# A change to a kernel

A Trainium2 kernel in raw Bass. Each change is traced through the code before it is run; then its result is given, and at the end why.

## The inputs

From the reference program:

~~~python
kernel_name = 'mk_prb_d2_jaxref_r8_40acb0'
~~~

The reference program's inputs, by name, type and shape:

~~~text
L0_attn_x: float32 [4, 512, 128]
L0_attn_W_disp: float32 [128, 256]
L0_attn_W_val: float32 [128, 128]
L0_attn_rel_pos_emb: float32 [64, 16]
L0_attn_W_strain: float32 [16, 16]
L0_attn_W_pos: float32 [16, 16]
L0_attn_W_bond: float32 [16, 1]
L0_attn_W_dmg: float32 [16, 16]
L0_attn_b_dmg: float32 [16]
L0_attn_W_dmg_out: float32 [16, 1]
L0_attn_b_dmg_out: float32 [1]
L0_attn_W_cproj: float32 [128, 128]
L0_ffn_scale: float32 [128]
L0_ffn_gate_w: float32 [16, 128]
L0_ffn_gate_b: float32 [16]
L0_ffn_mlp1_w: float32 [16, 256, 128]
L0_ffn_mlp1_b: float32 [16, 256]
L0_ffn_mlp2_w: float32 [16, 128, 128]
L0_ffn_mlp2_b: float32 [16, 128]
L1_attn_w_qkv: float32 [128, 384]
L1_attn_w_out: float32 [128, 128]
L1_ffn_rw1: float32 [128, 512]
L1_ffn_rb1: float32 [512]
L1_ffn_rw2: float32 [512, 8]
L1_ffn_rb2: float32 [8]
L1_ffn_W1: float32 [8, 128, 512]
L1_ffn_b1: float32 [8, 512]
L1_ffn_W2: float32 [8, 512, 128]
L1_ffn_b2: float32 [8, 128]
~~~

## The kernel

This version passes the check below. Parts that the changes do not touch are left out, as marked.

~~~python
from contextlib import ExitStack
import concourse.bass as bass
from concourse import mybir
F32 = mybir.dt.float32
F32R = mybir.dt.float32r
I32 = mybir.dt.int32
U32 = mybir.dt.uint32
BF16 = mybir.dt.bfloat16
ALU = mybir.AluOpType
ACT = mybir.ActivationFunctionType
AX = mybir.AxisListType
P = 128
B, T, C = 4, 512, 128
NT = T // P
TT = B * NT
H0, BD, HS = 16, 16, 8
WIN = 64
G = 2
HG = H0 // G
PAD = WIN - 1
TP = PAD + T + 1
JQ = WIN // 4
NG = 8
ORDER = (1, 0, 2, 3)
E0, K0, I0 = 16, 4, 128
LIMIT, ALPHA = 7.0, 1.702
H1, HD = 16, 8
HQ = 4
HP = H1 // 2
E1, K1, FF = 8, 2, 512
FQ = FF // P
TILES = B * T * K1 // P + E1 - 1
# ... lines 33 to 39 stand in the diff
PE_ITEMS = (1, 2, 4, 6, 7)
AFTER_PE = (2, 7)
NPE = len(PE_ITEMS)
SCALE1 = float(C) ** -0.5
class Count:
    def __init__(self, sem):
        self.sem, self.n = sem, 0
    def inc(self, instruction, by=1):
        instruction.then_inc(self.sem, by)
        self.n += by
        return self.n
def chain_of(engine, count):
    def link(instruction):
        engine.wait_ge(count.sem, count.inc(instruction))
    return link
def dram_rows(tensor, offset, dims):
    return bass.AP(tensor=tensor.tensor, offset=tensor.offset + offset, ap=dims)
def build(nc, t_in, out):
    ctx = ExitStack()
    with ctx:
        def sb(name, shape, dt=F32, where=ctx):
            return where.enter_context(nc.sbuf_tensor(name, shape, dt))
        def psum(name, shape, where=ctx):
            return where.enter_context(nc.psum_tensor(name, shape, F32))
        def sem(name):
            return ctx.enter_context(nc.semaphore(name))
        ident = sb("ident", [P, P])
        ACC = sb("ACC", [P, TT, C])
        nhalf = sb("nhalf", [P, TT])
        stats = sb("stats", [P, TT, 6])
        mv = sb("mv", [P, TT, 2])
        rstd = sb("rstd", [P, TT])
        attT = sb("attT", [P, G, 2, T])
        wcp = sb("wcp", [P, G, C])
        route = sb("route", [P, TT, E0])
        b2r = sb("b2r", [E0, C])
        d_zero = sem("d_zero")
        carried = (attT, wcp, route, b2r, d_zero, [])
        with ExitStack() as l0:
            first_layer(nc, t_in, l0, sb, psum, sem, ident, ACC, nhalf, stats, mv, rstd, carried)
        with ExitStack() as l1:
            second_layer(nc, t_in, out, l1, sb, psum, sem, ident, ACC, nhalf, stats, mv, rstd, carried)
def top_k_route(v, link, scores, route, m8, gt, eq, c0, c1, small, n_exp, k, exp_ready, exp_done):
    n = scores.shape[1]
    for t in range(n):
        last = v.max(m8[:, t, :], scores[:, t, :])
    link(last)
    full = [P, n, n_exp]
    kth = m8[:, :, k - 1:k].to_broadcast(full)
    v.tensor_tensor(gt[:], scores[:], kth, ALU.is_gt)
    link(v.tensor_tensor(eq[:], scores[:], kth, ALU.is_equal))
    v.tensor_reduce(small[:, 0, :], gt[:], AX.X, ALU.add)
    src, dst = eq, c0
    step = 1
    while step < n_exp:
        v.tensor_copy(dst[:, :, 0:step], src[:, :, 0:step])
        link(v.tensor_tensor(dst[:, :, step:], src[:, :, step:], src[:, :, :n_exp - step], ALU.add))
        src, dst = dst, (c1 if dst is c0 else c0)
        step *= 2
    link(v.tensor_scalar(small[:, 1, :], small[:, 0, :], -1.0, float(k), ALU.mult, ALU.add))
    need = small[:, 1, :].unsqueeze(2).to_broadcast(full)
    link(v.tensor_tensor(dst[:], src[:], need, ALU.is_le))
    link(v.tensor_tensor(dst[:], dst[:], eq[:], ALU.mult))
    link(v.tensor_tensor(gt[:], gt[:], dst[:], ALU.add))
    v.tensor_tensor(route[:], scores[:], m8[:, :, 0:1].to_broadcast(full), ALU.subtract).then_inc(exp_ready, 1)
    v.wait_ge(exp_done, 1)
    link(v.tensor_tensor(route[:], route[:], gt[:], ALU.mult))
    link(v.tensor_reduce(small[:, 0, :], route[:], AX.X, ALU.add))
    link(v.reciprocal(small[:, 1, :], small[:, 0, :]))
    return v.tensor_tensor(route[:], route[:], small[:, 1, :].unsqueeze(2).to_broadcast(full), ALU.mult)
def first_layer(nc, t_in, l0, sb, psum, sem, ident, ACC, nhalf, stats, mv, rstd, carried):
    x = t_in["L0_attn_x"].rearrange("b t c -> (b t) c").rearrange("(n p) c -> p n c", p=P)
    attT, wcp, route, b2r, d_zero, _ = carried
    xnT = sb("xnT", [P, B, TP], F32, l0)
    tT = sb("tT", [P, B, T], F32, l0)
    w1T = sb("w1T", [P, E0, I0], F32, l0)
    w2T = sb("w2T", [P, E0, C], F32, l0)
    b1T = sb("b1T", [P, E0], F32, l0)
    wad = sb("wad", [P, G, 2, P], F32, l0)
    PT = sb("PT", [P, WIN], F32, l0)
# ... lines 120 to 130 left out
        sem(n) for n in ("ad_pe", "ad_sb", "d_parts", "part1", "rest1", "part2", "part3", "ds_zero"))
    d_attn_w, d_gate_w, d_mlp_w = sem("d_attn_w"), sem("d_gate_w"), sem("d_mlp_w")
    xs = nc.dram_tensor("xs", [ROWS, C], F32, kind="Internal").ap()
    carried[-1].append(xs)
    band = nc.dram_tensor("band", [NT, P, 32 * P], F32, kind="Internal").ap()
    with ExitStack() as su:
# ... lines 137 to 216 left out
        def _(pool):
# ... lines 218 to 241 left out
            for hh in range(4):
                last = pool.memset(lones[:, hh, 8 * hh:8 * hh + 8], 1.0)
# ... lines 244 to 399 left out
        sem(n) for n in ("w1_staged", "h_ready", "xg_ready", "sig_ready", "s_ready", "y_ready", "y_used"))
# ... lines 401 to 405 left out
        sem(n) for n in ("band_pe", "band_act", "band_dve", "vw_pe", "vw_sb", "nd_pe", "rc_ready", "att_ready"))
    vp_zero, side_pe, side_sb = sem("vp_zero"), sem("side_pe"), sem("side_sb")
    for g in range(G):
        with ExitStack() as lp:
# ... lines 410 to 457 left out
            def _(v):
                def item(n, j, t0):
                    slot = n % RING
                    v.wait_ge(items_reduced, N0 + j + 1)
                    for s, extra in ((0, PT[:, bass.ds(j, 1)]), (1, bdmg[:, 0:1])):
                        if s == 0 or n not in PE_ITEMS:
                            ins = v.scalar_tensor_tensor(out=ring[:, slot, s, :, t0:T], in0=AD[:, s, :, bass.ds(j + t0, T - t0)],
# ... lines 465 to 480 left out
                def combine(c, it, u):
                    v.wait_ge(y_ready, u + 1)
                    for i in range(4):
                        a = ACC[:, 4 * c + i, :]
                        ins = v.scalar_tensor_tensor(out=a, in0=PY[:, i, :], scalar=route[:, 4 * c + i, bass.ds(HG * g + it, 1)],
                                                     in1=a, op0=ALU.mult, op1=ALU.add)
                    ins.then_inc(y_used, 1)
                def body(it, t0, t0_next):
# ... lines 489 to 495 left out
                    combine(0, it, u)
# ... lines 497 to 500 left out
                    combine(1, it, u + 1)
# ... lines 502 to 506 left out
                    combine(2, it, u + 2)
# ... lines 508 to 510 left out
                    combine(3, it, u + 3)
# ... lines 512 to 524 left out
            def _(act):
                def gelu(n, it, t0, between=None):
                    j, slot = 8 * it + n, n % RING
                    act.wait_ge(strain_ready, N0 + j + 1)
                    if n not in PE_ITEMS:
                        tiles = ring[:, slot, :, :, t0:T]
# ... lines 531 to 533 left out
                    tiles = ring[:, slot, 0, :, t0:T]
# ... lines 535 to 537 left out
                    act.activation(ring[:, slot, 1, 0:2, t0:T], SD[:, :, t0:T], ACT.Gelu, bias=bdmg[:, 0:1]).then_inc(sd_taken, 1)
# ... lines 539 to 543 left out
                    act.activation(ring[:, slot, 1, 2:4, t0:T], SD[:, :, t0:T], ACT.Gelu, bias=bdmg[:, 0:1]).then_inc(gelu_done, 1)
# ... lines 545 to 572 left out
            def _(pe):
                def reduce(n, j, q, t0):
                    slot, par = n % RING, (n // 4) % 2
# ... lines 576 to 578 left out
                    for s in range(2):
                        for b in range(B):
                            mm = pe.matmul(LG[32 * b:32 * b + 32, par, s, t0:T], lred[:, s, n % 4, :], ring[:, slot, s, b, t0:T],
                                           start=(n % 4 == 0), stop=(n % 4 == 3))
                    mm.then_inc(items_reduced, 1)
                def strain(n, it, half, t0):
                    if half:
                        pe.wait_ge(sd_taken, NPE * (D0 + it) + PE_ITEMS.index(n) + 1)
                    elif n in AFTER_PE:
# ... lines 588 to 641 left out
        with ExitStack() as sm:
# ... lines 643 to 685 left out
            def _(v):
# ... lines 687 to 702 left out
                def divide(k):
                    m, ti = M0 + k, ORDER[k]
                    v.wait_ge(nd_pe, m + 1)
                    v.reciprocal(rc[:], summed(k)[:, 0:2, :]).then_inc(rc_ready, 1)
# ... lines 707 to 720 left out
            def _(act):
# ... lines 722 to 727 left out
                def side(i):
# ... lines 729 to 731 left out
                    elif i % 2 == 0:
                        act.wait_ge(side_pe, i + 1)
                        act.copy(rtT[:], WB[0:E0, 2]).then_inc(side_sb, 1)
                def values(k):
                    m, par = M0 + k, k % 2
                    act.wait_ge(vw_pe, m + 1)
                    if k >= 2:
                        act.wait_ge(nd_pe, m - 1)
                    for hh in range(4):
                        ins = act.copy(vp[:, par, :, hh:HG:4, 8 * hh:8 * hh + 8],
                                       VW.rearrange("p (n h e) -> p n h e", n=8, e=HS)[:, :, hh:HG:4, :])
                    ins.then_inc(vw_sb, 1)
# ... lines 744 to 752 left out
                values(0)
                for k in range(NT):
                    turn(k)
                    side(2 * k)
                    if k + 1 < NT:
                        values(k + 1)
                    side(2 * k + 1)
            @block.tensor
            def _(pe):
# ... lines 762 to 784 left out
                def values(k):
                    m, ti = M0 + k, ORDER[k]
                    pe.wait_ge(vw_sb, m)
                    for n in range(8):
                        b, s = n // 2, 2 * ti + n % 2
                        mm = pe.matmul(VW[:, 64 * n:64 * n + 64], xnT[:, b, 64 * s:64 * s + P],
                                       wval[:, 64 * g:64 * g + 64], start=True, stop=True)
                    mm.then_inc(vw_pe, 1)
# ... lines 793 to 802 left out
                def gather(k):
# ... lines 804 to 810 left out
                    for bb in range(2):
                        for hh in range(4):
                            for t4 in range(4):
                                b, qd = 2 * bb + t4 // 2, t4 % 2
                                n = HG * b + 4 * qd + hh
                                pe.matmul(acc[32 * t4:32 * t4 + 32, bb, :], lones[:, hh, :], wtT[:, n, :],
                                          start=(hh == 0), stop=(hh == 3))
                    for bb in range(2):
                        for h in range(2):
                            for hh in range(4):
                                for t4 in range(4):
                                    b, qd = 2 * bb + t4 // 2, t4 % 2
                                    n = HG * b + 4 * qd + hh
                                    mm = pe.matmul(acc[32 * t4:32 * t4 + 32, 2 + bb, 64 * h:64 * h + 64],
                                                   vp[:, par, 2 * b + h, 4 * qd + hh, :], wtT[:, n, 64 * h:64 * h + 64],
                                                   start=(hh == 0), stop=(hh == 3))
# ... lines 827 to 830 left out
                values(0)
                pe.wait_ge(zs_ready, M0 + NT)
                for k in range(NT):
                    turn(k)
                    side(2 * k)
                    if k + 1 < NT:
                        values(k + 1)
                    gather(k)
                    side(2 * k + 1)
def second_layer(nc, t_in, out, l1, sb, psum, sem, ident, ACC, nhalf, stats, mv, rstd, carried):
# ... lines 841 to 847 left out
    NX = sb("NX", [P, NT, HQ, 4, 32], F32, l1)
    wq = sb("wq", [P, HQ, 4, 4, 8], F32, l1)
    wk = sb("wk", [P, HQ, 4, 4, 8], F32, l1)
    wv = sb("wv", [P, C], F32, l1)
    wo = sb("wo", [P, HQ, C], F32, l1)
# ... lines 853 to 878 left out
    with ExitStack() as su:
# ... lines 880 to 904 left out
        def _(sp):
            with nc.allow_non_contiguous_dma(reason="small weights"):
# ... lines 907 to 915 left out
                wout = t_in["L1_attn_w_out"].rearrange("(q h e) n -> h e q n", q=HQ, e=HD)
                for hh in range(4):
                    sp.dma_start(wo[32 * hh:32 * hh + HD, :, :], wout[hh]).then_inc(d_w[2], 16)
            sp.wait_ge(d_w[2], 80)
        @block.gpsimd
        def _(pool):
# ... lines 922 to 959 left out
            for q in range(HQ):
# ... lines 961 to 1005 left out
            act.wait_ge(b_sb, 1)
            for i in range(16):
                a, b = i % 4, i // 4
                act.wait_ge(hr_pe, i + 1)
                act.activation(HR[:, a, b, :], S[2 + i % 6][:, :], ACT.Relu, bias=rb1c[:, a:a + 1]).then_inc(hr_sb, 1)
            act.wait_ge(sc_pe, 1)
            act.copy(scT[:], S[1][:, :]).then_inc(sT_sb, 1)
            act.wait_ge(exp_ready, 1)
            act.activation(gate[:], gate[:], ACT.Exp).then_inc(exp_done, 1)
        @block.tensor
        def _(pe):
            def turn(b):
                pe.wait_ge(xn_ready, b + 1)
                for i in range(NT):
                    last = pe.transpose(S[b][:, P * i:P * i + P], XN[:, NT * b + i, :], ident[:])
                last.then_inc(xT_pe, 1)
            for b in range(B):
                r = 64 * (b % 2)
                for i in range(NT):
                    o = S[4 + b][:, P * i:P * i + P]
                    for g in range(G):
                        last = pe.matmul(o, attT[r:r + 64, g, b // 2, P * i:P * i + P], wcp[r:r + 64, g, :],
                                         start=(g == 0), stop=(g == G - 1))
                last.then_inc(cp_pe, 1)
                if b >= 2:
                    turn(b - 2)
            turn(B - 2)
            turn(B - 1)
            pe.wait_ge(xT_sb, B)
            pe.wait_ge(d_w[0], 16 * 7)
            pe.transpose(S[1][:, 0:E1 * FQ], b1r[:], ident[0:E1 * FQ, 0:E1 * FQ])
            pe.transpose(S[1][:, 64:64 + FQ], rb1r[:], ident[0:FQ, 0:FQ]).then_inc(b_pe, 1)
            for i in range(16):
                a, b = i % 4, i // 4
                if i >= 6:
                    pe.wait_ge(hr_sb, i - 5)
                pe.matmul(S[2 + i % 6][:, :], rw1[:, P * a:P * a + P], xT[:, b, :], start=True, stop=True).then_inc(hr_pe, 1)
            pe.wait_ge(hr_sb, 16)
            pe.wait_ge(b_sb, 1)
            pe.wait_ge(d_w[2], 80)
            for a in range(FQ):
                for b in range(B):
                    last = pe.matmul(S[1][32 * b:32 * b + 32, :], rw2[:, a, :], HR[:, a, b, :], start=(a == 0), stop=(a == FQ - 1))
            last.then_inc(sc_pe, 1)
            pe.wait_ge(sT_sb, 1)
            for n in range(NT):
                last = pe.transpose(S[0][:, P * n:P * n + P], scT[:, P * n:P * n + P], ident[:])
            last.then_inc(sT_pe, 1)
            pe.wait_ge(gate_ready, 1)
            for i in range(4):
                if i >= 2:
                    pe.wait_ge(gt_sb, i - 1)
                for n in range(4):
                    last = pe.transpose(S[2 + i % 2][0:E1, P * n:P * n + P], gate[:, 4 * i + n, :], ident[:])
                last.then_inc(gt_pe, 1)
            pe.wait_ge(gt_sb, 4)
            for i in range(4):
                if i >= 2:
                    pe.wait_ge(b2_sb, i - 1)
                for n in range(4):
                    last = pe.matmul(S[2 + i % 2][:, P * n:P * n + P], gateT[:, 4 * i + n, :], b2r1[:], start=True, stop=True)
                last.then_inc(b2_pe, 1)
    KS = sb("KS", [P, 2, HQ, T], F32R, l1)
    QS = sb("QS", [P, 2, HQ, T], F32R, l1)
    hi0 = sb("hi0", [P, 2, T], F32, l1)
    MX = sb("MX", [P, NT, HQ, 4], F32, l1)
    EX = sb("EX", [P, 2, 4, NT, T], F32, l1)
    ND = sb("ND", [P, 2, T], F32, l1)
    AT = attT[:].rearrange("p g b t -> p (g b) t")
    HB = sb("HB", [P, 2, FQ, P], F32, l1)
    w1s = sb("w1s", [P, AHEAD, FF], F32, l1)
    w2s = sb("w2s", [P, AHEAD, FQ, C], F32, l1)
    xl = sb("xl", [P, 2, 4, C], F32, l1)
    xsT = sb("xsT", [P, 2, 4, P], F32, l1)
    yo = sb("yo", [P, 2, 4, C], F32, l1)
    hi = (hi0[:], yo[:].rearrange("p a n c -> p (a n c)").rearrange("p (n t) -> p n t", n=2))
    yg = (XN, xT[:].rearrange("p b (n c) -> p (b n) c", c=C))
    SS = psum("SS", [P, 2, 2, T], l1)
    PHh = psum("PHh", [P, 2, 4, P], l1)
    PYy = psum("PYy", [P, 4, C], l1)
    PN = psum("PN", [P, T], l1)
    block = l1.enter_context(nc.Block())
    NQ = B * HQ
    front = ["q0", "q1", "k0", "k1", "v"] + [f"s{p}.{t}" for p in range(HP) for t in range(NT)] + ["t0", "t1"]
    def back_of(stage):
        names = []
# ... lines 1092 to 1106 stand in the diff
        for n in range(steps[s]):
            both = len(fronts[s]) > 0 and len(backs[s]) > 0
            for k, tasks in ((0, fronts[s]), (1, backs[s])):
                if n < len(tasks):
                    slot = k if both else n % 2
                    place[tasks[n]] = (slot, used[slot])
                    used[slot] += 1
    def slot_of(b, name):
# ... lines 1115 to 1123 stand in the diff
    d_w1, d_w2 = [sem(f"d_w1_{n}") for n in range(AHEAD)], [sem(f"d_w2_{n}") for n in range(AHEAD)]
    d_xl, d_yo = [sem("d_xl0"), sem("d_xl1")], [sem("d_yo0"), sem("d_yo1")]
    ph_ready, ph_done, y_pe, y_out, combined = (sem(n) for n in ("ph_ready", "ph_done", "y_pe", "y_out", "combined"))
    s_disp = Count(sem("s_disp"))
    pieces = []
    for tile in range(TILES):
        if tile % 4 == 0:
            pieces.append(("x", tile // 4))
        pieces.append(("h", tile))
        if tile >= 1:
            pieces.append(("y", tile - 1))
    pieces.append(("y", TILES - 1))
    bank_use = {piece: n for n, piece in enumerate(x for x in pieces if x[0] != "y")}
    tiles_of = [min(4, TILES - 4 * n) for n in range(GROUPS)]
    first_step = START_STEP + steps[0]
    offset = [sum(steps[:s]) for s in range(STAGES)]
    def part(s, n):
        i = offset[s] + n - first_step
        return pieces[i:i + 1] if 0 <= i < len(pieces) else []
    def filled_by(engine, b, name):
        engine.wait_ge(filled[slot_of(b, name)], use_of(b, name) + 1)
    def emptied(engine, b, name):
        engine.wait_ge(freed[slot_of(b, name)], use_of(b, name) + 1)
    @block.sync
    def _(sp):
        def load(n):
            if n >= 2:
                sp.wait_ge(ph_ready, bank_use["x", n - 2] + 1)
            sp.dma_start(xl[:, n % 2, :, :], xs[4 * P * n:4 * P * n + 4 * P, :].rearrange("(n p) c -> p n c", p=P)).then_inc(d_xl[n % 2], 16)
        def store(n):
            sp.wait_ge(y_out, n + 1)
            sp.dma_start(ys[4 * P * n:4 * P * n + 4 * P, :].rearrange("(n p) c -> p n c", p=P), yo[:, n % 2, :, :]).then_inc(d_yo[n % 2], 16)
        def weights(n):
            s = n % AHEAD
            e = sp.value_load(owneri[0:1, n:n + 1], min_val=0, max_val=E1 - 1)
            if n >= AHEAD:
                sp.wait_ge(ph_ready, bank_use["h", n - AHEAD] + 1)
            sp.dma_start(w1s[:, s, :], t_in["L1_ffn_W1"][bass.ds(e, 1), :, :].rearrange("o k f -> k (o f)")).then_inc(d_w1[s], 16)
            if n >= AHEAD:
                sp.wait_ge(y_pe, n - AHEAD + 1)
            sp.dma_start(w2s[:, s, :, :], t_in["L1_ffn_W2"][bass.ds(e, 1), :, :].rearrange("o (a p) c -> p (o a) c", p=P)).then_inc(d_w2[s], 16)
        sp.wait_ge(table_ready, 1)
        for n in range(AHEAD):
            weights(n)
        sp.wait_ge(d_scatter, 16 * TT * K1)
        load(0)
        load(1)
        for kind, n in pieces:
            if kind == "x" and n + 2 < GROUPS:
                load(n + 2)
            if kind == "y":
                if n + AHEAD < TILES:
                    weights(n + AHEAD)
                if n == TILES - 1 or n % 4 == 3:
                    store(n // 4)
        for b in range(B):
            sp.wait_ge(combined, b + 1)
            sp.dma_start(outd[:, NT * b:NT * b + NT, :], ACC[:, NT * b:NT * b + NT, :]).then_inc(d_done, 16)
        sp.wait_ge(d_done, 16 * B)
    @block.gpsimd
    def _(pool):
        pool.sem_inc(nd_copied, 1)
        pool.sem_inc(at_ready, 2)
        pool.wait_ge(slots_ready, 1)
        for t in range(TT):
            for k in range(K1):
                pool.indirect_dma_start(xs[:, :], bass.IndirectOffsetOnAxis(ap=sloti[:, k, t:t + 1], axis=0), XN[:, t, :], None,
                                        bounds_check=ROWS - 1, oob_is_err=True).then_inc(d_scatter, 16)
        pool.wait_ge(d_scatter, 16 * TT * K1)
        filled_by(pool, B - 1, "v")
        for n in range(2):
            pool.wait_ge(d_yo[n], 16 * ((GROUPS + 1 - n) // 2))
        for t in range(TT):
            for k in range(K1):
                pool.indirect_dma_start(yg[k][:, t, :], None, ys[:, :], bass.IndirectOffsetOnAxis(ap=sloti[:, k, t:t + 1], axis=0),
                                        bounds_check=ROWS - 1, oob_is_err=True).then_inc(d_gather[t // NT], 16)
    @block.tensor
    def _(pe):
        def fill(b, name):
            if use_of(b, name):
                pe.wait_ge(freed[slot_of(b, name)], use_of(b, name))
            return SS[:, slot_of(b, name), :, :]
        def experts(todo):
            for kind, n in todo:
                if kind == "y":
                    g = n // 4
                    pe.wait_ge(ph_done, bank_use["h", n] + 1)
                    pe.wait_ge(d_w2[n % AHEAD], 16 * (n // AHEAD + 1))
                    if n % 4 == 0 and g:
                        pe.wait_ge(y_out, g)
                    for a in range(FQ):
                        mm = pe.matmul(PYy[:, n % 4, :], HB[:, n % 2, a, :], w2s[:, n % AHEAD, a, :],
                                       start=(a == 0), stop=(a == FQ - 1))
                    mm.then_inc(y_pe, 1)
                    continue
                s = bank_use[kind, n]
                if s >= 2:
                    pe.wait_ge(ph_done, s - 1)
                if kind == "x":
                    pe.wait_ge(d_xl[n % 2], 16 * (n // 2 + 1))
                    for i in range(4):
                        mm = pe.transpose(PHh[:, s % 2, i, :], xl[:, n % 2, i, :], ident[:])
                    mm.then_inc(ph_ready, 1)
                    continue
                pe.wait_ge(ph_done, bank_use["x", n // 4] + 1)
                pe.wait_ge(d_w1[n % AHEAD], 16 * (n // AHEAD + 1))
                for a in range(FQ):
                    mm = pe.matmul(PHh[:, s % 2, a, :], w1s[:, n % AHEAD, P * a:P * a + P],
                                   xsT[:, n // 4 % 2, n % 4, :], start=True, stop=True)
                mm.then_inc(ph_ready, 1)
        def project(b, name):
            w = wq if name[0] == "q" else wk
            bank = fill(b, name)
            for n in range(2):
                mm = pe.matmul(bank[:, n, :], w[:, 2 * int(name[1]) + n].rearrange("p h s d -> p (h s d)"), xT[:, b, :], start=True, stop=True)
            mm.then_inc(filled[slot_of(b, name)], 1)
        def project_v(b):
            bank = fill(b, "v")
            for i in range(NT):
                mm = pe.matmul(bank[:, 0, P * i:P * i + P], xT[:, b, P * i:P * i + P], wv[:], start=True, stop=True)
            mm.then_inc(filled[slot_of(b, "v")], 1)
        def scores(b, name):
            p, t = int(name[1]), int(name[3])
            q = p // 2
            rows, cols = (QS, KS) if name[0] == "s" else (KS, QS)
            if name == "s0.0":
                emptied(pe, b, "k0")
                emptied(pe, b, "k1")
            if name == "e0.0":
                emptied(pe, b, "t0")
                emptied(pe, b, "t1")
            bank = fill(b, name)
            for n in range(2):
                r = 64 * (p % 2) + 32 * n
                mm = pe.matmul(bank[:, n, :], rows[r:r + 32, b % 2, q, P * t:P * t + P], cols[r:r + 32, b % 2, q, :], start=True, stop=True)
            mm.then_inc(filled[slot_of(b, name)], 1)
        def maxima_turn(b, name):
            i = int(name[1])
            if i == 0:
                pe.wait_ge(nx_ready, b + 1)
            bank = fill(b, name)
            for n in range(2):
# ... lines 1266 to 1281 stand in the diff
            bank = fill(b, name)
            pe.wait_ge(nd_copied, HQ * b + q + 2)
            pe.matmul(bank[:, 0, :], sel[:], ND[:, q % 2, :], start=True, stop=True).then_inc(filled[slot_of(b, name)], 1)
        def project_out(b):
            pe.wait_ge(at_ready, HQ * b + HQ + 2)
            bank = fill(b, "o")
            for i in range(NT):
                for q in range(HQ):
                    mm = pe.matmul(bank[:, 0, P * i:P * i + P], AT[:, q, P * i:P * i + P], wo[:, q, :],
                                   start=(q == 0), stop=(q == HQ - 1))
            mm.then_inc(filled[slot_of(b, "o")], 1)
        pe.wait_ge(ms_ready, 2)
        counted = gt[:].rearrange("p t e -> p (t e)")
        pe.matmul(PHh[:, 0, 0, :], low[:], counted, start=True, stop=True)
        pe.matmul(PHh[:, 1, 0, :], ones[:], counted, start=True, stop=True).then_inc(counts_pe, 1)
        for s in range(STAGES):
            for n in range(steps[s]):
                if n < len(fronts[s]):
                    b, name = fronts[s][n]
                    if name == "v":
                        project_v(b)
                    elif name[0] in "qk":
                        project(b, name)
                    elif name[0] == "s":
                        scores(b, name)
                    else:
                        maxima_turn(b, name)
                if n < len(backs[s]):
                    b, name = backs[s][n]
# ... lines 1311 to 1325 stand in the diff
        def experts(todo):
            for kind, n in todo:
                if kind == "y":
                    continue
                s = bank_use[kind, n]
                if kind == "x":
                    act.wait_ge(ph_ready, s + 1)
                    act.copy(xsT[:, n % 2], PHh[:, s % 2]).then_inc(ph_done, 1)
                    continue
                if n == 0:
                    act.wait_ge(table_ready, 1)
                e = act.value_load(owneri[0:1, n:n + 1], min_val=0, max_val=E1 - 1)
                act.wait_ge(ph_ready, s + 1)
                if n >= 2:
                    act.wait_ge(y_pe, n - 1)
                for a in range(FQ):
                    ins = act.activation(HB[:, n % 2, a, :], PHh[:, s % 2, a, :], ACT.Relu,
                                         bias=b1c[:, bass.ds(e, 1), a:a + 1].rearrange("p o a -> p (o a)"))
                ins.then_inc(ph_done, 1)
        def high_part(b, name):
            filled_by(act, b, name)
            slot = slot_of(b, name)
            bias = zcol[:, 0:1] if name[0] == "q" else onesrow[:, 0:1]
            act.activation(hi[slot].bitcast(F32R), SS[:, slot, :, :], ACT.Identity, bias=bias).then_inc(hi_ready, 1)
        def copy_v(b):
            filled_by(act, b, "v")
            if b >= 2:
                act.wait_ge(nd_ready, HQ * (b - 1))
            slot = slot_of(b, "v")
            act.copy(VA[:, b % 2, :, :, 0:HD], SS[:, slot, 0, :].rearrange("p (t h e) -> p t h e", t=NT, e=HD)).then_inc(freed[slot], 1)
        def exps(b, name):
            p, t = int(name[1]), int(name[3])
            Q, hh, slot = HQ * b + p // 2, 2 * (p % 2), slot_of(b, name)
            filled_by(act, b, name)
            if Q >= 2 and hh == 0 and t == 0:
                act.wait_ge(nd_ready, Q - 1)
            act.activation(EX[:, Q % 2, hh:hh + 2, t, :], SS[:, slot, :, :], ACT.Exp, scale=SCALE1).then_inc(freed[slot], 1)
        def copy_nd(Q):
            act.wait_ge(nd_ready, Q + 1)
            act.wait_ge(at_ready, Q + 1)
            act.copy(ND[:, Q % 2, :], PN[:]).then_inc(nd_copied, 1)
        act.wait_ge(ms_ready, 2)
        for s in range(STAGES):
            for n in range(steps[s]):
                if n < len(fronts[s]):
                    b, name = fronts[s][n]
                    if name == "v":
                        copy_v(b)
                    elif name[0] in "qk":
                        high_part(b, name)
                if n < len(backs[s]):
# ... lines 1377 to 1386 stand in the diff
    def _(v):
        link = chain_of(v, s_disp)
        def dispatch():
            tot = PHh[:, 1, 0, :].rearrange("p (t e) -> p t e", t=TT)
            before = PHh[:, 0, 0, :].rearrange("p (t e) -> p t e", t=TT)
            full = [P, TT, E1]
            v.wait_ge(counts_pe, 1)
            link(v.tensor_copy(pick1[:, 0], tot))
            src, step = pick1[:, 0], 1
            for n in range(4):
                dst = cum[:, n % 2]
                v.tensor_copy(dst[:, 0:step, :], src[:, 0:step, :])
                link(v.tensor_tensor(dst[:, step:, :], src[:, step:, :], src[:, :TT - step, :], ALU.add))
                src, step = dst, 2 * step
            total = cum[:, 1, TT - 1, :]
            v.tensor_tensor(cum[:, 0], cum[:, 1], tot, ALU.subtract)
            link(v.scalar_tensor_tensor(out=above[:], in0=tick[:, 0:TT].unsqueeze(1).to_broadcast([P, E1, TT]), scalar=float(P),
                                        in1=total.unsqueeze(2).to_broadcast([P, E1, TT]), op0=ALU.mult, op1=ALU.is_lt))
            v.tensor_tensor(rank[:], cum[:, 0], before, ALU.add)
            link(v.tensor_reduce(held[:, 0, :], above[:], AX.X, ALU.add))
            src, step = held[:, 0], 1
            for n in range(3):
                dst = ends[:, n % 2]
                v.tensor_copy(dst[:, 0:step], src[:, 0:step])
                link(v.tensor_tensor(dst[:, step:], src[:, step:], src[:, :E1 - step], ALU.add))
                src, step = dst, 2 * step
            last = ends[:, 0, :]
            tiles = ROWS // P
            v.tensor_tensor(owner[:], last.unsqueeze(1).to_broadcast([P, tiles, E1]), tick[:].unsqueeze(2).to_broadcast([P, tiles, E1]), ALU.is_le)
            link(v.tensor_tensor(held[:, 1, :], last, held[:, 0, :], ALU.subtract))
            v.tensor_reduce(ownerf[:], owner[:], AX.X, ALU.add)
            link(v.scalar_tensor_tensor(out=rank[:], in0=held[:, 1, :].unsqueeze(1).to_broadcast(full), scalar=float(P), in1=rank[:],
                                        op0=ALU.mult, op1=ALU.add))
            v.tensor_scalar(owneri[:], ownerf[:], float(E1 - 1), None, ALU.min).then_inc(table_ready, 1)
            src, step = gt, 1
            for n in range(3):
                dst = pick1[:, n % 2]
                v.tensor_copy(dst[:, :, 0:step], src[:, :, 0:step])
                link(v.tensor_tensor(dst[:, :, step:], src[:, :, step:], src[:, :, :E1 - step], ALU.add))
                src, step = dst, 2 * step
            for k in range(K1):
                link(v.scalar_tensor_tensor(out=pick1[:, 1], in0=pick1[:, 0], scalar=float(k + 1), in1=gt[:], op0=ALU.is_equal, op1=ALU.mult))
                v.tensor_tensor(cum[:, 0], pick1[:, 1], rank[:], ALU.mult)
                link(v.tensor_tensor(cum[:, 1], pick1[:, 1], gate[:], ALU.mult))
                v.tensor_reduce(slotf[:, k, :], cum[:, 0], AX.X, ALU.add)
                link(v.tensor_reduce(gates[:, k, :], cum[:, 1], AX.X, ALU.add))
            v.tensor_copy(sloti[:], slotf[:]).then_inc(slots_ready, 1)
        def low_part(b, name):
            slot, i = slot_of(b, name), int(name[1])
            dst = QS if name[0] == "q" else KS
            v.wait_ge(hi_ready, 4 * b + front.index(name) + 1)
            v.scalar_tensor_tensor(out=dst[:, b % 2, 2 * i:2 * i + 2, :], in0=hi[slot],
                                   scalar=neglo[:, 0:1] if name[0] == "q" else neglo[:, 1:2],
                                   in1=SS[:, slot, :, :], op0=ALU.mult, op1=ALU.add).then_inc(freed[slot], 1)
        def maxima(b, name):
            p, t, slot = int(name[1]), int(name[3]), slot_of(b, name)
            hh = 2 * (p % 2)
            filled_by(v, b, name)
            v.tensor_reduce(MX[:, t, p // 2, hh:hh + 2], SS[:, slot, :, :], AX.X, ALU.max).then_inc(freed[slot], 1)
        def negative_maxima(b):
            for t in range(NT - 2, NT):
                emptied(v, b, f"s{HP - 1}.{t}")
            m = MX[:].rearrange("p t q h -> p (t q) h")
            nx = NX[:].rearrange("p t q h r -> p (t q) h r")
            v.tensor_scalar(nx[:, :, :, 24].bitcast(F32R), m, -1.0, None, ALU.mult).then_inc(nx_hi, 1)
            v.wait_ge(nx_hi, b + 1)
            v.scalar_tensor_tensor(out=nx[:, :, :, 25], in0=m, scalar=-1.0, in1=nx[:, :, :, 24], op0=ALU.mult,
                                   op1=ALU.subtract).then_inc(nx_ready, 1)
        def add_maxima(b, name):
            i, slot = int(name[1]), slot_of(b, name)
            filled_by(v, b, name)
            part_q = QS[:, b % 2, 2 * i:2 * i + 2, :]
            v.tensor_tensor(part_q, part_q.bitcast(F32), SS[:, slot, :, :], ALU.add).then_inc(freed[slot], 1)
        def experts(todo):
            for kind, n in todo:
                g, w = n // 4, tiles_of[n // 4] if kind == "y" else 0
                if kind == "y" and n % 4 == w - 1:
                    v.wait_ge(y_pe, n + 1)
# ... lines 1465 to 1475 stand in the diff
            filled_by(v, b, "o")
            a = ACC[:, NT * b:NT * b + NT, :].rearrange("p t c -> p (t c)")
            v.tensor_tensor(a, a, SS[:, slot, 0, :], ALU.add).then_inc(freed[slot], 1)
        def combine(b):
            v.wait_ge(d_gather[b], 16 * NT * K1)
            emptied(v, b, "o")
            for k in range(K1):
                if k:
                    link(ins)
                for t in range(NT * b, NT * b + NT):
                    a = ACC[:, t, :]
                    ins = v.scalar_tensor_tensor(out=a, in0=yg[k][:, t, :], scalar=gates[:, k, t:t + 1], in1=a, op0=ALU.mult, op1=ALU.add)
            ins.then_inc(combined, 1)
        for s in range(STAGES):
            for n in range(steps[s]):
                if n < len(fronts[s]):
                    b, name = fronts[s][n]
                    if name[0] in "qk":
                        low_part(b, name)
                    elif name[0] == "s":
                        maxima(b, name)
                        if name == f"s{HP - 1}.{NT - 1}":
                            negative_maxima(b)
                    elif name[0] == "t":
                        add_maxima(b, name)
                    if s == 0 and name == "v":
                        dispatch()
                if n < len(backs[s]):
                    b, name = backs[s][n]
# ... lines 1505 to 1514 stand in the diff
    import concourse.bacc as bacc
    from concourse.bass_utils import run_bass_kernel_spmd
    nc = bacc.Bacc("TRN2", target_bir_lowering=False, num_devices=1)
    arrays, handles = {}, {}
    for name in inputs:
        a = np.ascontiguousarray(inputs[name])
        arrays[f"in_{name}"] = a
        handles[name] = nc.dram_tensor(f"in_{name}", a.shape, mybir.dt.from_np(a.dtype), kind="ExternalInput").ap()
    out = nc.dram_tensor("out", _OUT[0], F32, kind="ExternalOutput").ap()
    build(nc, handles, out)
    return run_bass_kernel_spmd(nc, [arrays], core_ids=[0]).results[0]["out"]
~~~

## The check

Each version is built for the chip and then run in the instruction-level simulator with its race detector on. The run must end, and the outputs must be finite and agree with the reference within bounds. A version can fail by a data race, a semaphore race, a deadlock, NaN or inf, wrong values, a read of memory that it has not written, or a refusal by the build. The simulator fills memory that was never written with NaN and refuses most reads of bytes that still belong to an earlier tile. The race detector takes semaphore waits and drains, with what follows from them, as order. Queue order serves between TensorE's matmuls and transposes, except in the row-tile case below; on another engine it does not order a compute instruction's write after an earlier compute instruction's read, whatever the distance. It also counts as data races, when nothing orders them, two engines on one PSUM bank and 32-partition quadrant, reads included; two matmuls from different row tiles of one tiling mode into one bank and quadrant; and two Pool instructions in which different Q7 cores both read or both write the same 16 partitions, the cores being counted from each operand's start partition. A wait on an engine's compute instruction covers its earlier compute instructions. Most reads of SBUF or PSUM bytes last written under another tensor's name are refused, padding included.

## Change 1, to the kernel above

~~~diff
--- before.py
+++ after.py
@@ -33,7 +33,7 @@
 GROUPS = -(-TILES // 4)
 ROWS = 4 * GROUPS * P
 AHEAD = 3
-START_STEP = 12
+START_STEP = 8
 EPS = 1e-5
 MASKED = -3.0e38
 RING = 4
@@ -1092,15 +1092,15 @@
         for Q in range(HQ * (stage - 1), HQ * stage):
             for n in range(2 * NT):
                 names.append((Q // HQ, f"e{2 * (Q % HQ) + n // NT}.{n % NT}"))
-                if n == 6 and Q >= 1:
-                    names.append(((Q - 1) // HQ, f"d{(Q - 1) % HQ}"))
-                if n == 2 and Q % HQ == 1 and Q > HQ:
+                if n == 0 and Q >= 2:
+                    names.append(((Q - 2) // HQ, f"d{(Q - 2) % HQ}"))
+                if n == 6 and Q % HQ == 1 and Q > HQ:
                     names.append((Q // HQ - 1, "o"))
         return names
     STAGES = B + 1
     fronts = [[(s, name) for name in front] if s < B else [] for s in range(STAGES)]
     backs = [back_of(s) if s else [] for s in range(STAGES)]
-    backs[B] += [(B - 1, f"d{HQ - 1}"), (B - 1, "o")]
+    backs[B] += [(B - 1, f"d{HQ - 2}"), (B - 1, f"d{HQ - 1}"), (B - 1, "o")]
     steps = [max(len(fronts[s]), len(backs[s])) for s in range(STAGES)]
     place, used = {}, [0, 0]
     for s in range(STAGES):
@@ -1115,9 +1115,12 @@
         return place[b, name][0]
     def use_of(b, name):
         return place[b, name][1]
+    def group_step(b, name):
+        return HQ * b + int(name[1]) // 2, NT * (int(name[1]) % 2) + int(name[3])
+    value_steps = (0, 3, 6, 9, 12, 14, 16)
     filled = [sem("slot0_filled"), sem("slot1_filled")]
     freed = [sem("slot0_freed"), sem("slot1_freed")]
-    hi_ready, nx_hi, nx_ready = (sem(n) for n in ("hi_ready", "nx_hi", "nx_ready"))
+    hi_ready, nx_hi, nx_ready, inverted = (sem(n) for n in ("hi_ready", "nx_hi", "nx_ready", "inverted"))
     nd_ready, nd_copied, at_ready = (sem(n) for n in ("nd_ready1", "nd_copied", "at_ready"))
     counts_pe, slots_ready, table_ready = sem("counts_pe"), sem("slots_ready"), sem("table_ready")
     d_scatter, d_gather, d_done = sem("d_scatter"), [sem(f"d_gather{b}") for b in range(B)], sem("d_done")
@@ -1266,16 +1269,17 @@
                 for t in range(NT):
                     mm = pe.transpose(bank[:, n, P * t:P * t + P], NX[:, t, 2 * i + n].rearrange("p h r -> p (h r)"), ident[:])
             mm.then_inc(filled[slot_of(b, name)], 1)
-        def values(Q, t):
+        def values(Q, first, end):
             b, q = Q // HQ, Q % HQ
-            if t == 0:
+            if first == 0:
                 for i in range(NT - 2, NT):
                     emptied(pe, b, f"e{2 * q + 1}.{i}")
                 pe.wait_ge(nd_copied, Q + 1)
-            for hh in range(4):
+            for i in range(first, end):
+                t, hh = i // 4, i % 4
                 mm = pe.matmul(PN[32 * hh:32 * hh + 32, :], VA[:, b % 2, t, 4 * q + hh, :], EX[:, q % 2, hh, t, :],
                                start=(t == 0), stop=(t == NT - 1))
-            if t == NT - 1:
+            if end == 4 * NT:
                 mm.then_inc(nd_ready, 1)
         def sums(b, name):
             q = int(name[1])
@@ -1311,15 +1315,14 @@
                     if name == "o":
                         project_out(b)
                     elif name[0] == "d":
-                        if s == B and n >= len(backs[s]) - 2:
-                            for t in range(NT):
-                                values(NQ - 1, t)
+                        if (b, name) == (B - 1, f"d{HQ - 1}"):
+                            values(NQ - 1, 0, 4 * NT)
                         sums(b, name)
                     else:
                         scores(b, name)
-                        Q, i = HQ * b + int(name[1]) // 2, NT * (int(name[1]) % 2) + int(name[3])
-                        if i < NT and Q >= 1:
-                            values(Q - 1, i)
+                        Q, i = group_step(b, name)
+                        if i + 1 < len(value_steps) and Q >= 1:
+                            values(Q - 1, value_steps[i], value_steps[i + 1])
                 experts(part(s, n))
     @block.scalar
     def _(act):
@@ -1377,10 +1380,10 @@
                     b, name = backs[s][n]
                     if name[0] == "e":
                         exps(b, name)
-                        Q, i = HQ * b + int(name[1]) // 2, NT * (int(name[1]) % 2) + int(name[3])
-                        if i == NT and Q >= 1:
+                        Q, i = group_step(b, name)
+                        if i == 6 and Q >= 1:
                             copy_nd(Q - 1)
-                    elif s == B and n == len(backs[s]) - 2:
+                    elif (b, name) == (B - 1, f"d{HQ - 1}"):
                         copy_nd(NQ - 1)
                 experts(part(s, n))
     @block.vector
@@ -1465,11 +1468,19 @@
                     if g >= 2:
                         v.wait_ge(d_yo[g % 2], 16 * (g // 2))
                     v.tensor_copy(yo[:, g % 2, 0:w, :], PYy[:, 0:w, :]).then_inc(y_out, 1)
-        def normalise(b, name):
+        def take_sums(b, name):
             q, slot = int(name[1]), slot_of(b, name)
             filled_by(v, b, name)
-            v.reciprocal(AT[:, q, :], SS[:, slot, 0, :]).then_inc(freed[slot], 1)
-            emptied(v, b, name)
+            v.tensor_copy(AT[:, q, :], SS[:, slot, 0, :]).then_inc(freed[slot], 1)
+        def invert(Q, first, end):
+            b, q = Q // HQ, Q % HQ
+            if first == 0:
+                emptied(v, b, f"d{q}")
+            cols = AT[:, q, P * first:P * end]
+            v.reciprocal(cols, cols).then_inc(inverted, 1)
+        def normalise(Q, so_far):
+            q = Q % HQ
+            v.wait_ge(inverted, so_far)
             v.tensor_tensor(AT[:, q, :], ND[:, q % 2, :], AT[:, q, :], ALU.mult).then_inc(at_ready, 1)
         def add_out(b):
             slot = slot_of(b, "o")
@@ -1505,10 +1516,21 @@
                     if name == "o":
                         add_out(b)
                     elif name[0] == "d":
-                        normalise(b, name)
+                        take_sums(b, name)
+                        if b == B - 1 and int(name[1]) < HQ - 1:
+                            combine(int(name[1]))
+                        Q = HQ * b + int(name[1])
+                        if Q >= NQ - 2:
+                            invert(Q, 0, NT)
+                            normalise(Q, NT * (NQ - 2) + Q - (NQ - 2) + 1)
+                    else:
+                        Q, i = group_step(b, name)
+                        if Q >= 2 and 1 <= i <= NT:
+                            invert(Q - 2, i - 1, i)
+                        if Q >= 2 and i == NT + 1:
+                            normalise(Q - 2, NT * (Q - 1))
                 experts(part(s, n))
-        for b in range(B):
-            combine(b)
+        combine(B - 1)
 _OUT = ((B, T, C), "float32")
 def kernel(**inputs):
     import numpy as np
~~~

### Trace

1. The hunks in order.
 - `START_STEP` goes from 12 to 8, so expert pieces begin four steps earlier (PHh, PYy, xl, yo).
 - `back_of`: `d(Q-2)` now follows `n == 0` of group Q, and `o` follows `n == 6` of groups with `Q % HQ == 1`. The tail of `backs[B]` becomes d2, d3, o.
 - New `group_step`, `value_steps` and semaphore `inverted`.
 - PE `values(Q, first, end)` splits 16 matmuls into PN over six steps, and `nd_ready` is incremented only at `end == 16`.
 - PE loop: the last values run before d3, and the others run at i = 0..5.
 - ACT: `copy_nd(Q-1)` moves from i = 4 to i = 6.
 - DVE: `normalise` is split into `take_sums`, four `invert` pieces and `normalise`, on AT, ND and `inverted`.
 - DVE: `combine(0..2)` moves into the last stage.

2. START_STEP: `first_step = START_STEP + steps[0]`, so piece x0 lands at stage 1, step 8. PHh banks 0 and 1 hold the dispatch counts until DVE reads them. PE's x0 waits `d_xl[0]`; that load waits `d_scatter`, and the scatter waits `slots_ready`, which is the last dispatch instruction. PHh is therefore read before it is overwritten. yo doubles as `hi[1]`, used for slot 1 in stage 0 only, because from stage 1 the fronts take slot 0. The first yo copy is in stage 1 and waits `y_pe`. PE got there through `fill` waits on `freed[1]`, which cover the low_part reads of yo. That orders the early yo write.

3. The nd_copied and at_ready counts. Pool starts nd_copied at 1 and at_ready at 2. `sums` for Q-2 waits `nd_copied >= HQ*b + q + 2`, which is Q. copy_nd(Q-2) raises it to Q, at i = 6 of group Q-1, before the d task in group Q. copy_nd(Q-1) waits `at_ready >= Q`; normalise(Q-3) brings it to 2 + (Q-2) = Q, in group Q-1. That protects ND slot (Q-1)%2. `values(Q-1, 0, 3)` waits `nd_copied >= Q`, so PN has been read by copy_nd(Q-2). These counts agree.

4. `inverted`: for Q = 2, take_sums(d0) comes after e0.0, then invert(0, 0, 1) at i = 1 waits `emptied`, which orders it after the copy into AT. Pieces i = 1..4 give 4 increments. normalise(0) at i = 5 waits `NT*(Q-1)` = 4. For Q = 15, normalise(13) waits 4·14 = 56 = 14 groups × 4, matching. At the tail, Q = 14 adds one increment and waits 4·14 + 0 + 1 = 57; Q = 15 waits 58. DVE reads SBUF fp32 in place over identical patterns, which is no partial overlap. AT and ND start at partition 0.

5. The split of values: (0,3), (3,6), (6,9), (9,12), (12,14), (14,16). `start=(t == 0)` falls on i = 0..3 of the matmuls, one per quadrant hh, so each quadrant gets one first flag. The accumulation is sound. What did move is the time of the `nd_ready` increment: from the group's i = 3 to its i = 5. Every waiter on `nd_ready` has to be walked.
 - `exps` waits `nd_ready >= Q-1` at the first task of group Q. values(Q-2) ended in group Q-1, so this is met.
 - `copy_nd(Q-1)` waits `nd_ready >= Q` at i = 6, after i = 5. Met, provided PE can reach i = 5.
 - `copy_v(b)` for b >= 2 has `act.wait_ge(nd_ready, HQ * (b - 1))`. It sits in the front list, whose pace is independent of the group.

6. Can copy_v(2) be satisfied? Stage 2 has b = 2 in front and Q = 4..7 in back. The front order is `q0, q1, k0, k1, v, s0.0`, so v is step 4 and s0.0 is step 5. copy_v(2) needs `nd_ready >= 4`, which values(3) supplies. Group 3, still in stage 1, issues values(2); values(3) belongs to group 4, at the start of stage 2.
 The back list of stage 2, group Q = 4:
 - step 0: e0.0, i = 0, matmuls 0..2
 - step 1: d2 (new place)
 - step 2: e0.1, i = 1, matmuls 3..5
 - step 3: e0.2, i = 2, matmuls 6..8
 - step 4: e0.3, i = 3, matmuls 9..11
 - step 5: e1.0, i = 4, matmuls 12..13
 - step 6: e1.1, i = 5, matmuls 14..15, `nd_ready` becomes 4.
 Under the old placement, i = 3 stood at back step 3, so the increment preceded front step 4. Now it is at back step 6, two steps after the waiter.

7. Can PE run ahead to back step 6 while ACT stands at copy_v? Both lists are non-empty in stage 2, so `slot = k if both`: front tasks use slot 0 and back tasks slot 1, each a single buffer. Front precedes back in each step on PE and ACT.
 - PE step 4 front: project_v(2) needs k1 freed by DVE. k1's high part was done by ACT at step 3, so this is fine.
 - PE step 4 back: e0.3 into slot 1 needs e0.2 freed, by ACT at back step 3. Done.
 - ACT step 4 front: copy_v(2) gets `filled_by`, then blocks on `nd_ready >= 4`. The count is 3.
 - PE step 5 front: `scores(2, "s0.0")` passes `emptied` for k0 and k1, then calls `fill`, `pe.wait_ge(freed[slot_of(b, name)], use_of(b, name))` on slot 0. The previous use of slot 0 is v, and the only increment for that use is `.then_inc(freed[slot], 1)` on copy_v itself. PE blocks.
 PE has not issued matmuls 12..15 of values(3), so `nd_ready` stays at 3. PE waits for ACT's copy_v and ACT waits for PE's values(3), a closed cycle.

8. Might another increment of `nd_ready` break it? Pool pre-increments `nd_copied` by 1 and `at_ready` by 2, not `nd_ready`. The only printed increment is `mm.then_inc(nd_ready, 1)` in `values`, and the diff leaves copy_v alone. Nor can slot 1 help: even with slot 0 ignored, e1.0 at back step 5 needs e0.3 freed by exps, which stands on ACT behind copy_v. The cycle closes twice. No data-dependent timing enters, since every wait is on a count.

9. Remaining places, briefly. Stage 1 has no such wait (`b >= 2` fails for b = 1). Groups 0..3 there run with d0 and d1 in groups 2 and 3; each d frees slot 1 through take_sums on DVE, which waits only for `filled`, so PE proceeds. take_sums writes AT[0] and AT[1] for the first time in this layer, before any project_out. The early combines and the later project_out stand in stages never reached. Nothing printed before stage 2, step 4 shows an unordered access in the new code.

10. Weighing: the counts of the pipeline, the in-place inversion and the PN flags close. The one fault found is the order of `nd_ready` against the front list in stage 2, certain on every schedule, since in-order PE and ACT queues wait on each other. The forecast is a deadlock at copy_v(2) and s0.0, before any later effect.

Verdict before the run: it deadlocks (chance of passing: 3 in 100).

### Result

The version deadlocked.

~~~text
DeadlockException: Deadlock detected!
simulate(): machine quiescent with 29 timeline(s) still parked — deadlock:
  core 0 I-10416: parked on SemWait { wait: SyncWait { sync_type: semaphore, id: 214, ant_name: Some("slot0_filled"), wait_mode: sem_ge_imm, wait_value: Some(103), wait_reg: None }, receive_overhead_ns: 8 }
  core 0 I-11230: parked on SemWait { wait: SyncWait { sync_type: semaphore, id: 216, ant_name: Some("slot0_freed"), wait_mode: sem_ge_imm, wait_value: Some(64), wait_reg: None }, receive_overhead_ns: 29 }
  core 0 I-13188: parked on SemWait { wait: SyncWait { sync_type: semaphore, id: 222, ant_name: Some("nd_ready1"), wait_mode: sem_ge_imm, wait_value: Some(4), wait_reg: None }, receive_overhead_ns: 8 }
[cut]
~~~

## Trying a fix

Step 7 found it: ACT's `nd_ready1` 4 is `copy_v(2)`, PE's `slot0_freed` 64 is s0.0; `slot0_filled` 103 is Pool awaiting v of batch 3, a bystander. VA's reuse needs that wait, so v must move past back step 6; dispatch stays after k1.

~~~diff
--- before.py
+++ after.py
@@ -1087,5 +1087,6 @@
     block = l1.enter_context(nc.Block())
     NQ = B * HQ
-    front = ["q0", "q1", "k0", "k1", "v"] + [f"s{p}.{t}" for p in range(HP) for t in range(NT)] + ["t0", "t1"]
+    front = ["q0", "q1", "k0", "k1"] + [f"s{p}.{t}" for p in range(HP) for t in range(NT)] + ["t0", "t1"]
+    front.insert(7, "v")
     def back_of(stage):
         names = []
@@ -1510,5 +1511,5 @@
                     elif name[0] == "t":
                         add_maxima(b, name)
-                    if s == 0 and name == "v":
+                    if s == 0 and name == "k1":
                         dispatch()
                 if n < len(backs[s]):
~~~

In stages 2 and 3, v stands at front step 7, after back step 6 has issued the last matmuls of values(3) or values(7). Neither needs `copy_v`. The q and k indices in `hi_ready` stay, v remains the last projection from xT, and VA is filled before its next stage. Stage 0 moves v to slot 1, which `place` follows. The remaining risk is a fault in the tail or early combines that the deadlock hid. Chance of passing: 83 in 100.

The patched version passed the check.

The run confirms that with both edits the version passes; it was not run on a chip. The patch cures the cycle and keeps the wait that guards VA. "v must move past back step 6" is too strong: at front step 6, PE issues `project_v` and then back step 6 without needing `copy_v`. The patch gives up the early v projection and copy. The `"k1"` hunk was not tested alone; no run shows it to be needed.

## Why change 1 failed

The deciding rule is the code's own: in-order streams, and waits that no other increment can meet. `copy_v(2)` overwrites `VA[:, 0]`, which values(3) still reads, so its wait is a real guard. Before the change, the increment came one step ahead of v. A chip would hang too; the Trainium skill's page on debugging hangs lists unsatisfiable semaphore waits as a cause.

The trace in hindsight. Steps 6 and 7 decided it, and they hold: the order of back step 6 against front steps 4 and 5.

Step 9 is false in "the later project_out stand in stages never reached": the `o` of batch 0 is placed in group Q = 5 of stage 2, and stage 2 is entered; only its later steps are not reached. The early combines do stand in stage 4, never reached. Step 4 also misnames a task: in group Q = 2, d0 directly follows `e4.0`, since `2 * (Q % HQ)` is 4, not `e0.0`; its counts are unaffected.

The first result bears out the closed cycle of step 7; the second closure of step 8 was not reached. The counts of steps 3 and 4 were mostly unused in that run. The patched version ran through them to the end and passed, and no second fault showed.

To carry over. When an increment is moved later in a software pipeline, list every wait on that semaphore, including those in the other task list, and compare step numbers. A cycle closes if the producer, before it issues that increment, needs something that only the waiter, or an instruction behind it in its queue, supplies. Here that was a single slot.
